# A transformer layer over sixteen batch elements: rotary causal attention, squared-ReLU MLP and spike-rate outputs

A Trainium2 kernel in raw Bass, and a series of changes to it. Each change is traced through the code, then its result is given.

The kernel walks over 16 batch elements in overlapping intervals, each a list of 18 steps with five places, and every engine but the sync engine follows tables such as `T_AT`, `QK_AT`, `MLP_AT` and `O_AT` to decide what it issues at a place. The tensor engine issues transposes, query/key, value, score, MLP and output products into PSUM banks such as `proj_bank` and the two `fc_bank` banks. ScalarE, VectorE and GpSimd evacuate, rotate, square, split into high and low parts and turn the MLP results in `y_sb` into spike rates added to `rs`, while the sync engine issues loads and stores. No order between engines is implicit: producers increment named semaphores and consumers wait for counts, mostly computed from the batch index, the item or the half.

## The inputs

The reference program's inputs, by name, type and shape:

~~~text
L0_attn_x: float32 [16, 1024, 256]
L0_attn_Wq: float32 [256, 256]
L0_attn_bq: float32 [256]
L0_attn_Wk: float32 [256, 256]
L0_attn_bk: float32 [256]
L0_attn_Wv: float32 [256, 256]
L0_attn_bv: float32 [256]
L0_attn_Wo: float32 [256, 256]
L0_attn_bo: float32 [256]
L0_attn_token_positions: int32 [512]
L0_ffn_W_fc: float32 [1024, 256]
L0_ffn_W_proj: float32 [256, 1024]
~~~

## The kernel

This version passes the check below. Parts that the changes do not touch are left out, as marked.

~~~python
from contextlib import ExitStack
import numpy as np
import concourse.bass as bass
from concourse import mybir
F32, F32R, BF16, I32 = mybir.dt.float32, mybir.dt.float32r, mybir.dt.bfloat16, mybir.dt.int32
ALU, ACT, AX = mybir.AluOpType, mybir.ActivationFunctionType, mybir.AxisListType
P = 128
B, S, D = 16, 1024, 256
H, DK, F = 16, 16, 1024
NF = DK // 2
THETA, LN_EPS, SCALE = 10000.0, 1e-5, 1.0 / DK ** 0.5
BETA, THRESHOLD, STEPS = 0.9, 1.0, 5
NT = S // P
G = 512
NG = S // G
KD = D // P
NFT = F // P
NTILE = H // 2
NQUAD = H // 4
VW = DK + 1
MASKED = -1e30
BOUND_HALF = 131 / 256
HEADROOM = 60.0 / SCALE
GAP_LIMIT = (64.0 / SCALE + HEADROOM) / (BOUND_HALF + 0.5)
UNITS = [((0, 0),), ((1, 0), (3, 0)), ((2, 0), (6, 1)), ((0, 1),), ((4, 1),), ((5, 1), (7, 1)), ((1, 1),), ((2, 1),),
         ((3, 1),)]
assert sorted(x for u in UNITS for x in u) == [(kt, g) for kt in range(NT) for g in range(NG) if (g + 1) * G > kt * P]
NU = len(UNITS)
NUNIT = NQUAD * NU
NSLOT = 2
NSTEP = NUNIT // 2
NFC = NG * NFT
HB = 4
T2 = G // 2
NTG = S // T2
ITEMS_OF_GROUP = NFT // 2
assert NTG * ITEMS_OF_GROUP == NFC
CARRIED = 2
def first_query(kt, g):
    return max(kt * P, g * G)
def width(kt, g):
    return (g + 1) * G - first_query(kt, g)
def column(n, seg):
    return sum(width(*x) for x in UNITS[n % NU][:seg])
assert all(column(n, len(UNITS[n])) == G for n in range(NU))
def diagonals(n):
    return [column(n, seg) for seg, (kt, g) in enumerate(UNITS[n % NU]) if kt // (G // P) == g]
RUNS = {2: ((0, 0), (1, 0), (1, 1), (2, 0)), 3: ((3, 0), (4, 0)), 4: ((5, 0), (5, 1), (6, 0)), 5: ((7, 0), (8, 0), (2, 1)),
        6: ((9, 0), (10, 0), (10, 1), (11, 0)), 7: ((12, 0), (13, 0)), 8: ((14, 0), (14, 1), (15, 0)),
        9: ((16, 0), (17, 0), (11, 1))}
RUN_AT = {n + h * NSTEP // 2: [(u + 2 * NU * h, seg) for u, seg in run] for h in range(2) for n, run in RUNS.items()}
WEIGHED = [x for n in sorted(RUN_AT) for x in RUN_AT[n]]
NSEG = len(WEIGHED)
assert len(set(WEIGHED)) == NSEG == NQUAD * sum(map(len, UNITS))
LAST_RUN = RUN_AT.pop(NSTEP)
BUFFER = (0, 1, 2, 3, 4, 0, 1, 3, 4, 0, 1, 2, 3, 0, 1, 0, 3, 0, 1, 0, 2, 3, 4, 0, 1, 3, 4, 0, 1, 2, 3, 0, 1, 0, 3, 1)
NPB = 1 + max(BUFFER)
BEFORE = [max(m for m in range(n - NUNIT, n) if BUFFER[m % NUNIT] == BUFFER[n]) for n in range(NUNIT)]
WEIGHED_BY = [1 + max(n for n, (m, seg) in enumerate(WEIGHED) if m == u) for u in range(NUNIT)]
GROUP_END = {}
for place, (u, seg) in enumerate(WEIGHED):
    GROUP_END[u // NU, UNITS[u % NU][seg][1]] = place + 1
GROUP_START = [0] + list(GROUP_END.values())[:-1]
assert list(GROUP_END) == [(q, g) for q in range(NQUAD) for g in range(NG)]
NUMER_AT = {n: end for n, run in RUN_AT.items() for end in GROUP_END if WEIGHED[GROUP_END[end] - 1] == run[-1]}
NUMER_AT[0] = (NQUAD - 1, NG - 1)
assert len(NUMER_AT) == NQUAD * NG
MASKS_BEFORE = [sum(bool(diagonals(m)) for m in range(n)) for n in range(NUNIT + 1)]
NMASK = MASKS_BEFORE[-1]
PLACES = 5
VALUES_AT = {(0, 0): ((0, 0),), (0, 3): ((0, 1), (1, 0)), (1, 0): ((1, 1),), (1, 3): ((2, 0),), (1, 4): ((2, 1),)}
VALUES_BARE = {(0, 0): ((0, 0),), (0, 3): ((0, 1),), (1, 3): ((2, 0),), (1, 4): ((2, 1),)}
TAKE_V_AT = {(0, 3): (0,), (1, 0): (1,), (1, 4): (2, 3)}
TAKE_V_BARE = {(0, 3): (0, 1), (1, 4): (2, 3)}
T_AT = {2: (0, 1, 2), 3: (3,)}
QK_AT = {(2, 4): (0, 0), (3, 1): (0, 1), (3, 3): (1, 0), (4, 0): (1, 1), (4, 3): (2, 0), (5, 0): (2, 1),
         (5, 3): (3, 0), (6, 0): (3, 1)}
ROTATE_AT = {at: u for at, (u, turn) in QK_AT.items() if turn}
SUM_QK_AT = {(3, 2): 0, (4, 2): 1, (5, 2): 2, (6, 2): 3}
PLANE_AT = {(3, 4): 0, (4, 4): 1, (5, 4): 2, (6, 4): 3}
SQUARE_AT = {(4, 2): 0, (5, 2): 1, (6, 2): 2, (7, 2): 3}
LOW_QK_AT = {(7, 2): 3}
O_AT = {4: 0, 5: 1, 6: 2, 7: 3}
NORM_AT = 8
NORM_PAIR = 4 * NORM_AT + 2
MLP_AT = {(6, 3): (0,), (7, 0): (1,), (7, 4): (2,), (8, 2): (3, 4), (8, 4): (5, 6), (9, 3): (7, 8), (10, 0): (9,),
          (10, 3): (10,), (11, 0): (11, 12), (11, 3): (13, 14), (12, 0): (15,), (12, 3): (16,), (13, 0): (17,),
          (13, 3): (18,), (14, 0): (19, 20), (14, 3): (21, 22), (15, 0): (23,), (15, 3): (24,),
          (16, 0): (25,), (16, 3): (26,), (17, 0): (27, 28), (17, 3): (29,)}
MLP_FIRST = {(6, 4): (0,), (7, 0): (1,), (8, 0): (2,), (8, 2): (3, 4), (9, 0): (5,), (9, 3): (6,), (9, 4): (7,),
             (10, 0): (8,), (10, 1): (9,), (10, 4): (10,), (11, 0): (11,), (11, 3): (12,), (11, 4): (13,),
             (12, 0): (14,), (12, 3): (15,), (12, 4): (16,), (13, 0): (17,)}
MLP_FINAL = {(4, 0): (0,), (4, 3): (1,), (8, 0): (2,), (8, 3): (3,), (9, 0): (4,), (9, 3): (5,), (10, 0): (6,),
             (10, 1): (7,), (11, 0): (8,), (11, 3): (9,), (12, 0): (10,), (12, 3): (11,), (13, 0): (12,),
             (13, 3): (13,), (14, 0): (14,), (14, 3): (15,), (15, 0): (16,), (15, 3): (17,)}
Y_AT, Y_FIRST = {(10, 0): 0, (13, 0): 1, (16, 0): 2}, {(10, 1): 0, (13, 0): 1}
Y_FINAL = {(11, 3): 2, (15, 3): 3}
Y_CARRIED_AT = (1, 0)
for table, count in ((MLP_AT, 2 * (NFC - 1)), (MLP_FIRST, 2 * (NFT + 1)), (MLP_FINAL, 2 * (NFT + 1))):
    assert sorted(sum(table.values(), ())) == list(range(count))
def expanded_by(turn):
    return (0, 1) if turn == 1 else (turn // 2 + 1,) if turn % 2 else ()
def expanded_at(turns, n_items):
    return {at: x for at, m in turns.items() if (x := tuple(i for t in m for i in expanded_by(t) if i < n_items))}
RELU_AT = {**expanded_at(MLP_AT, NFC), (7, 0): (0,), (7, 3): (1,)}
RELU_FIRST = {**expanded_at(MLP_FIRST, NFT), (7, 0): (0,), (7, 3): (1,)}
RELU_FINAL = {at: tuple(i + NFT for i in x) for at, x in expanded_at(MLP_FINAL, NFT).items()}
for table, items in ((RELU_AT, range(NFC)), (RELU_FIRST, range(NFT)), (RELU_FINAL, range(NFT, NFC))):
    assert sorted(sum(table.values(), ())) == list(items)
def mlp_of(first, final):
    return MLP_FIRST if first else MLP_FINAL if final else MLP_AT
def relu_of(first, final):
    return RELU_FIRST if first else RELU_FINAL if final else RELU_AT
def y_of(first, final):
    return Y_FIRST if first else Y_FINAL if final else Y_AT
INVERT_LAST, DIVIDE_LAST, INVERT_AT, DIVIDE_AT = (1, 3), (3, 0), (11, 0), (14, 0)
SPIKES_HERE = {(8, 3): (0, 0), (8, 4): (0, 1), (9, 1): (0, 2), (9, 2): (0, 3), (9, 3): (0, 4), (9, 4): (0, 5),
               (10, 2): (1, 0), (10, 3): (1, 1), (10, 4): (1, 2), (11, 1): (1, 3), (11, 2): (1, 4), (11, 3): (1, 5)}
SPIKES_NEXT = {(14, 1): (0, 0), (14, 2): (0, 1), (14, 3): (0, 2), (14, 4): (0, 3), (15, 1): (0, 4), (15, 2): (0, 5),
               (15, 3): (1, 0), (15, 4): (1, 1), (16, 1): (1, 2), (16, 2): (1, 3), (16, 3): (1, 4), (17, 1): (1, 5)}
SPIKES_FINAL = {(16, 0): 0, (17, 0): 1}
BIAS_HERE_AT, BIAS_NEXT_AT = {(8, 2): (0,), (10, 2): (1,)}, {(14, 2): (0,), (15, 4): (1,)}
STATS_AT = {(10, 3): range(0, 4), (11, 4): range(4, 8)}
VAR_AT, ROOT_AT = (11, 4), (12, 0)
XN_AT, XN_FIRST = {(16, 4): range(0, 4), (17, 4): range(4, 8)}, {(13, 4): range(NT)}
def spike_thresholds():
    f = np.float32
    def count(y):
        mem, spikes = f(0), 0
        for _ in range(STEPS):
            reset = f(mem - f(THRESHOLD) > 0)
            mem = f(f(f(BETA) * mem + y) - reset * f(THRESHOLD))
            spikes += bool(mem - f(THRESHOLD) > 0)
        return spikes
# ... lines 135 to 143 left out
def layer_kernel(nc, x, wqk, bqk, wv, bv, wfc, wproj, wo, bo, tables, consts, selectors, out):
    edges = spike_thresholds()
    with ExitStack() as ctx:
        KB = 1024
        def here():
            return (nc.sbuf_base + 31) // 32 * 32
        def sb(name, shape, dt=F32):
            return ctx.enter_context(nc.sbuf_tensor(name, shape, dt))
        def over(name, shape, dt, at):
            return nc.alloc_sbuf_tensor_at(name, shape, dt, offset=at)
# ... lines 154 to 194 left out
        sel_in = over("sel_in", [P, 5 * H], F32, probs_at + 8 * KB)
        bv_rep = over("bv_rep", [P, KD, P], F32, probs_at + 16 * KB)
        const = sb("const", [P, 2 * P])
        ident, causal = const[:, 0:P], const[:, P:2 * P]
# ... lines 199 to 201 left out
        bqk_sb, neg_bqk = sb("bqk_sb", [P, 4]), sb("neg_bqk", [P, 4])
        bv_sb, bo_sb = sb("bv_sb", [P, KD]), sb("bo_sb", [P, D])
        stats = sb("stats", [P, NT, 6])
        mean, var, mean_gap, rstd = (sb(n, [P, NT]) for n in ("mean", "var", "mean_gap", "rstd"))
# ... lines 206 to 209 left out
        flag = sb("flag", [1, 1], I32)
        recip_dram = nc.dram_tensor("recip_dram", [KD, H // KD, S], F32, kind="Internal").ap()
        qk_dram = nc.dram_tensor("qk_dram", [B, 2, 2, 2, P, S], F32, kind="Internal").ap()
        shift_dram = nc.dram_tensor("shift_dram", [B, 2, NTILE, S], F32, kind="Internal").ap()
        acc_dram = nc.dram_tensor("acc_dram", [B, S, D], F32, kind="Internal").ap()
        pair = [ctx.enter_context(nc.psum_tensor(f"pair{i}", [P, 2, G], F32)) for i in range(4)]
        pv_bank = pair[2][:, 0, :]
        proj_bank, fc_bank = pair[2][:, 1, :], (pair[3][:, 0, :], pair[3][:, 1, :])
        v_bank = (fc_bank[0], fc_bank[1], fc_bank[0], fc_bank[1])
        xT_bank = (proj_bank, fc_bank[0], fc_bank[1], proj_bank)
        qk_bank = fc_bank
        o_bank = (proj_bank, proj_bank, proj_bank, proj_bank)
        end_bank = (fc_bank[0], fc_bank[1], proj_bank, pair[0][:, 0, :])
        norm_bank, first_norm_bank = pair[0][:, 0, :], pair[1][:, 0, :]
        bias_bank = pair[0][:, 0, 0:D]
        def sem(name):
            return ctx.enter_context(nc.semaphore(name))
        w_in = [sem(f"w_in_{n}") for n in ("qk", "v", "fc", "proj")]
        w_hi, w_lo = ([sem(f"w_{part}_{n}") for n in ("qk", "v", "fc", "proj")] for part in ("hi", "lo"))
        warm = sem("warm")
        consts_in, table_in, bias_in, wo_in = sem("consts_in"), sem("table_in"), sem("bias_in"), sem("wo_in")
        cleared, consts_done = sem("cleared"), sem("consts_done")
        bias_rep, bias_ps, bias_done = sem("bias_rep"), sem("bias_ps"), sem("bias_done")
        x_in = sem("x_in")
        stats_done, var_done = sem("stats_done"), sem("var_done")
# ... lines 235 to 242 left out
        v_turn, qk_turn, fc_turn, proj_turn = sem("v_turn"), sem("qk_turn"), sem("fc_turn"), sem("proj_turn")
        wo_ps, out_done = sem("wo_ps"), sem("out_done")
        fin_in = [sem(f"fin_in{n}") for n in range(4)]
        out_sent = [sem(f"out_sent{n}") for n in range(4)]
# ... lines 247 to 264 left out
        NMAX = H * NT
        QMAX = NMAX // NQUAD
        RING_DMAS = 2 * 3 * 2 + 1
        stood = sem("stood")
        def alone(eng, s, value):
            eng.wait_ge(s, value)
            eng.sem_inc(stood, 1)
        block = ctx.enter_context(nc.Block())
        def items_before(b, again):
            return (b + 1) * NFC - (0 if again else NFT)
        def halves_before(b, again):
            return (b + 1) * NG - (0 if again else 1)
        def copies_before(b, again):
            return halves_before(b, again) * 2
        def first_item(b, first, final, again):
            return 0 if first else items_before(b, again) - (NFT if final else 0)
        def half_of(b, g, first, final, again):
            return g if first else halves_before(b, again) + g - (1 if final else 0)
        @block.sync
        def _(sp):
            def rows(t, d):
                return t[d].rearrange("(t p) d -> p t d", p=P)
# ... lines 287 to 297 left out
            def load_x(nb, d):
                alone(sp, norm_ps, nb + 1)
                sp.dma_start(xn[:, :, :], rows(x, d)).then_inc(x_in, 16)
# ... lines 301 to 317 left out
            def load_ring(b, d, quad, used):
                if used is not None:
                    alone(sp, scores_ps, used)
                ring(d, quad, ring_in[quad % 2])
            def store_shift(d, landed):
                for g in range(NG):
                    sp.dma_start(shift_dram[d].rearrange("h t s -> (h t) s")[:, g * G:(g + 1) * G],
                                 shift[g * H:(g + 1) * H, :].bitcast(F32)).then_inc(landed, 16)
# ... lines 326 to 330 left out
            def store_acc(b, d, g, a, again):
                alone(sp, acc_done, (b * 2 + g + again) * 2 + a + 1)
                sp.dma_start(rows(acc_dram, d)[:, 4 * g + 2 * a:4 * g + 2 * a + 2, :], rs[a][:, :, :]
                             ).then_inc(acc_out[a], 16)
# ... lines 335 to 339 left out
            def store_back():
                for a in range(2):
                    alone(sp, acc_done, B * 4 + a + 1)
                    sp.dma_start(rows(out, 0)[:, 4 + 2 * a:6 + 2 * a, :], rs[a][:, :, :]).then_inc(acc_out[a], 16)
# ... lines 344 to 349 left out
            def store_out(b, d, n):
                alone(sp, out_done, b * 4 + n + 1)
                sp.dma_start(rows(out, d)[:, 2 * n:2 * n + 2, :], fin[n][:, :, :]).then_inc(out_sent[n], 16)
# ... lines 353 to 374 left out
            def exact(nb, d):
# ... lines 376 to 382 left out
                ring(d, 0, exact_ring[0])
            def interval(b, att, last, more, norm, final=False, again=False, x_at=None):
                nb = b + 1
                d, nd = (b - B, nb - B) if again else (b, nb)
# ... lines 387 to 463 left out
        def _(pool):
            def chained(ins):
                ins.then_inc(ln_step, 1)
# ... lines 467 to 473 left out
            LN_OPS = 5
# ... lines 475 to 488 left out
            def low_weight(n):
                hi, lo, whole = ((wfc_hi, wfc_lo, wfc_in), (wproj_hi, wproj_lo, wproj_in))[n - 2]
                pool.wait_ge(w_hi[n], 1)
                pool.tensor_tensor(lo[:, :, :], whole[:, :, :], hi[:, :, :].bitcast(F32), ALU.subtract).then_inc(w_lo[n], 1)
# ... lines 493 to 497 left out
            def sum_qk(nb, u):
                pool.wait_ge(rot_done, nb * 4 + u + 1)
                pool.tensor_tensor(rot[u % 2][:, :, :], rot[u % 2][:, :, :], rot_b[u % 2][:, :, :], ALU.add
                                   ).then_inc(rot_sum, 1)
            def widest_gap():
                alone(pool, gap_done, B)
                pool.partition_all_reduce(gap_all[:, :], gap[:, :], NG * H, bass.bass_isa.ReduceOp.max
                                          ).then_inc(gap_max, 1)
            def h_low(item, i):
                pool.wait_ge(h_hi_done, item + i + 1)
                pool.tensor_tensor(h_lo[i % HB][:, :], h_sq[i % HB][:, :], h_hi[i % HB][:, :].bitcast(F32),
                                   ALU.subtract).then_inc(h_lo_done, 1)
            def mask(b, n):
# ... lines 511 to 515 left out
                ins.then_inc(mask_done, 1)
            def interval(b, att, last, more, norm, first=False, final=False, again=False):
                nb = b + 1
                item = first_item(b, first, final, again)
# ... lines 520 to 558 left out
        def _(act):
            def high_xT(tb, n):
                g, k = n // 2, n % 2
                act.wait_ge(xT_ps, tb * 4 + n + 1)
                act.activation(xT_hi[:, k, g * G:(g + 1) * G], xT_bank[n], ACT.Copy).then_inc(xT_hi_done, 1)
            def plane_qk(nb, u):
# ... lines 565 to 567 left out
                act.activation(planes[u % 2][:, :, :], rot[u % 2][:, :, :], ACT.Copy).then_inc(plane_hi, 1)
            def square_qk(nb, u, tb):
                act.wait_ge(rot_sum, nb * 4 + u + 1)
                if u == 0:
                    act.wait_ge(xT_ps, tb * 4 + 4)
                act.activation(squares[:, u, :, :], rot[u % 2][:, :, :], ACT.Square).then_inc(sq_done, 1)
            def take_v(b, n):
                act.wait_ge(v_ps, b * 4 + n + 1)
                act.activation(v_sb[:, 2 * n:2 * n + 2, :, 0:DK], v_bank[n].rearrange(
                    "p (t h d) -> p t h d", t=2, d=DK), ACT.Copy).then_inc(v_copied, 1)
            def rectify(nb, item, i):
# ... lines 579 to 590 left out
                act.wait_ge(fc_ps, item + i + 1)
                act.activation(h_sq[i % HB][:, :], fc_bank[i % 2], ACT.Relu).then_inc(relu_done, 1)
            def weigh(b, n, pr, last):
                before = BEFORE[n]
# ... lines 595 to 600 left out
            def high_weight(n):
                hi, whole = ((wqk_hi, wqk_in), (wv_hi, wv_in), (wfc_hi, wfc_in), (wproj_hi, wproj_in))[n]
                act.wait_ge(w_in[n], 16)
                act.activation(hi[:, :, :], whole[:, :, :], ACT.Copy).then_inc(w_hi[n], 1)
            def interval(b, att, last, more, norm, first=False, final=False, again=False):
                nb = b + 1
                tb = nb + again
# ... lines 608 to 647 left out
        def _(dve):
            def low_weight(n):
                hi, lo, whole = ((wqk_hi, wqk_lo, wqk_in), (wv_hi, wv_lo, wv_in))[n]
                dve.wait_ge(w_hi[n], 1)
                dve.tensor_tensor(lo[:, :, :], whole[:, :, :], hi[:, :, :].bitcast(F32), ALU.subtract).then_inc(w_lo[n], 1)
            def small_constants():
                dve.wait_ge(consts_in, 16 * 3)
                dve.tensor_copy(sel[:, :], sel_in[:, :]
                                ).then_inc(consts_done, 1)
                dve.tensor_scalar(neg_bqk[:, :], bqk_sb[:, :], -1.0, None, ALU.mult).then_inc(consts_done, 1)
                dve.memset(gap[:, :], 0.0).then_inc(gap_clear, 1)
            def replicate_bias():
# ... lines 660 to 663 left out
            def whole_bias():
                dve.wait_ge(bias_ps, 1)
                dve.tensor_tensor(bo_sb[:, :], bo_sb[:, :], bias_bank, ALU.add).then_inc(bias_done, 1)
            def statistics(xb, t):
                if t == 0:
                    dve.wait_ge(x_in, xb * 16 + 16)
                dve.bn_stats(stats[:, t, :], xn[:, t, :]).then_inc(stats_done, 1)
            def variance(xb):
# ... lines 672 to 677 left out
                dve.tensor_tensor(mean_gap[:, :], mean_gap[:, :], mean_gap[:, :], ALU.mult).then_inc(vec_step, 1)
                dve.tensor_scalar(mean[:, :], mean[:, :], 0.5, None, ALU.mult).then_inc(vec_step, 1)
                dve.tensor_scalar(var[:, :], var[:, :], 1.0 / D, LN_EPS, ALU.mult, ALU.add).then_inc(vec_step, 1)
                dve.wait_ge(vec_step, base + 6)
                dve.scalar_tensor_tensor(var[:, :], mean_gap[:, :], 0.25, var[:, :], ALU.mult, ALU.add
                                         ).then_inc(var_done, 1)
            def normalise(xb, t):
                dve.wait_ge(rstd_done, xb + 1)
                dve.tensor_scalar(xn[:, t, :], xn[:, t, :], mean[:, t:t + 1], rstd[:, t:t + 1],
                                  ALU.subtract, ALU.mult).then_inc(xn_done, 1)
            def low_xT(tb, n):
                g, k = n // 2, n % 2
                cols = slice(g * G, (g + 1) * G)
                dve.wait_ge(xT_hi_done, tb * 4 + n + 1)
                dve.tensor_tensor(xT_lo[:, k, cols], xT_bank[n], xT_hi[:, k, cols].bitcast(F32),
                                  ALU.subtract).then_inc(xT_lo_done, 1)
            def rotate(nb, u, eo, used):
                g, is_k = u // 2, u % 2
                cos, sin = (table[:, n, g * G:(g + 1) * G] for n in range(2))
                part, part_b = rot[u % 2], rot_b[u % 2]
                bias = bqk_sb[:, 2 * is_k + eo:2 * is_k + eo + 1]
                neg_bias = neg_bqk[:, 2 * is_k + 1:2 * is_k + 2]
                bank = qk_bank[eo]
                dve.wait_ge(qk_ps, nb * 8 + 2 * u + eo + 1)
                if eo == 0:
                    if u < 2 and used is not None:
                        dve.wait_ge(proj_done, used)
                    if u >= 2:
                        dve.wait_ge(plane_lo, nb * 4 + u - 1)
                        dve.wait_ge(sq_done, nb * 4 + u - 1)
                    dve.scalar_tensor_tensor(part[:, 0, :], bank, bias, cos, ALU.add, ALU.mult)
                    dve.scalar_tensor_tensor(part[:, 1, :], bank, bias, sin, ALU.add, ALU.mult).then_inc(rot_even, 1)
                else:
                    if u >= 2:
                        dve.wait_ge(planes_out[u % 2], (nb * 2 + 1) * 2 * 16)
                    dve.scalar_tensor_tensor(part_b[:, 0, :], bank, neg_bias, sin, ALU.subtract, ALU.mult, reverse0=True)
                    dve.scalar_tensor_tensor(part_b[:, 1, :], bank, bias, cos, ALU.add, ALU.mult).then_inc(rot_done, 1)
            def low_qk(nb, u):
                dve.wait_ge(plane_hi, nb * 4 + u + 1)
                dve.tensor_tensor(rot_b[u % 2][:, :, :].bitcast(F32R), rot[u % 2][:, :, :], planes[u % 2][:, :, :].bitcast(F32), ALU.subtract
                                  ).then_inc(plane_lo, 1)
            def invert(b, k):
                dve.wait_ge(denom_in, (b * NQUAD + 2 * k + 2) * 16)
                dve.reciprocal(denom[:, :], denom[:, :]).then_inc(recip_done, 1)
            def divide(b, k):
                dve.wait_ge(numer_in[k], (b + 1) * 2 * 4 * 16)
                dve.wait_ge(recip_in, (b * KD + k + 1) * 16)
                dve.tensor_tensor(attn[:, k, :], attn[:, k, :], recip_rows[:, :], ALU.mult).then_inc(attn_done, 1)
            def finish(b, n, banks=o_bank):
                dve.wait_ge(fin_in[n], b * 16 + 16)
                dve.wait_ge(wo_ps, b * 4 + n + 1)
                dve.tensor_tensor(fin[n][:, :, :], banks[n].rearrange("p (t d) -> p t d", d=D), fin[n][:, :, :], ALU.add
                                  ).then_inc(out_done, 1)
            def bound(nb, bank):
                STEPS_HERE = 5
# ... lines 733 to 740 left out
                dve.wait_ge(bound_step, base + 5)
                dve.tensor_scalar(k_low[:, :], k_max[:, :], -HEADROOM / BOUND_HALF, None, ALU.add).then_inc(low_done, 1)
                dve.wait_ge(gap_clear, 1)
                dve.wait_ge(gap_done, nb)
# ... lines 745 to 749 left out
            def raise_flag():
                dve.wait_ge(gap_max, 1)
                dve.tensor_scalar(flag[:, :], gap_all[0:1, :], GAP_LIMIT, None, ALU.is_gt).then_inc(flag_done, 1)
            def exact(nb, d):
                flat = pair[0][:, :, :].rearrange("p a q -> p (a q)")
# ... lines 755 to 768 left out
            def activate_h(item, i):
                dve.wait_ge(relu_done, item + i + 1)
                sq, hi = h_sq[i % HB][:, :], h_hi[i % HB][:, :]
                dve.tensor_tensor(sq, sq, sq, ALU.mult).then_inc(sq_h, 1)
                dve.wait_ge(sq_h, item + i + 1)
                dve.tensor_copy(hi, sq).then_inc(h_hi_done, 1)
            def spikes(half, added, a, s, biased=None):
                base = (half * 2 + a) * STEPS
                y = y_sb[:, a, :]
                if s == 0:
                    dve.wait_ge(y_copied, half * 2 + a + 1)
                    dve.wait_ge(acc_done, added)
                    dve.tensor_scalar(count[:, :], y, edges[s], None, ALU.is_gt).then_inc(spike_step, 1)
                elif s < STEPS:
                    dve.wait_ge(spike_step, base + s)
                    dve.scalar_tensor_tensor(count[:, :], y, edges[s], count[:, :], ALU.is_gt, ALU.add
                                             ).then_inc(spike_step, 1)
                else:
                    if biased is None:
                        dve.wait_ge(rs_in[a], (B * 2 + 1) * 16)
                    else:
                        dve.wait_ge(rs_biased, biased)
                    dve.wait_ge(spike_step, base + STEPS)
                    dve.scalar_tensor_tensor(
                        rs[a][:, :, :], count[:, :].rearrange("p (t d) -> p t d", d=D), 1.0 / STEPS,
                        rs[a][:, :, :], ALU.mult, ALU.add).then_inc(acc_done, 1)
            def take_y(items, group):
                dve.wait_ge(proj_done, items)
                dve.tensor_copy(y_sb[:, group % 2, :], proj_bank).then_inc(y_copied, 1)
            def take_numer(b, quad, g, last):
                dve.wait_ge(pv_done, b * NSEG + GROUP_END[quad, g])
                if g == 0 and quad % 2 == 0 and (last or quad):
                    dve.wait_ge(numer_in[0 if quad else 1], (b * 2 + quad) * 4 * 16)
                    dve.wait_ge(denom_in, (b * NQUAD + quad) * 16)
                dve.tensor_copy(numer[quad % 2][:, g * G:(g + 1) * G], pv_bank).then_inc(numer_done, 1)
            def interval(b, att, last, more, norm, first=False, final=False, again=False, bare=False):
                nb = b + 1
                tb = nb + again
                item = first_item(b, first, final, again)
                expanded, y_at = relu_of(first, final), y_of(first, final)
                for at in ((n, place) for n in range(NSTEP) for place in range(PLACES)):
                    n, place = at
                    if att and (last or again) and at == Y_CARRIED_AT:
                        take_y(items_before(b, again), NTG - 1)
                    if (more or final) and at in y_at:
                        take_y(item + (y_at[at] + 1) * ITEMS_OF_GROUP, y_at[at])
                    if last and at == (0, 2):
                        take_numer(b - 1, *NUMER_AT[n], last)
                    for m in T_AT.get(n, ()) if place == 2 and (more or final) else ():
                        low_xT(tb, m)
                    if att and n and place == 2 and n in NUMER_AT:
                        take_numer(b, *NUMER_AT[n], last)
                    if last and at == INVERT_LAST:
                        invert(b - 1, 1)
                    if last and at == DIVIDE_LAST:
                        divide(b - 1, 1)
                    if more and at in ROTATE_AT:
                        u = ROTATE_AT[at]
                        if first and u == 0:
                            dve.wait_ge(table_in, 16)
                            dve.wait_ge(consts_done, 2)
                        rotate(nb, u, 0, items_before(b, again) if att else None)
                        if u:
                            low_qk(nb, u - 1)
                        rotate(nb, u, 1, None)
                    if last and place == 2 and n in O_AT:
                        finish(b - 1, O_AT[n])
                    if more and at in LOW_QK_AT:
                        low_qk(nb, LOW_QK_AT[at])
                    if more and at == (NORM_AT, 2):
                        bound(nb, first_norm_bank if first else norm_bank)
                        if first:
                            replicate_bias()
                    for i in expanded.get(at, ()) if more or final else ():
                        activate_h(item, i)
                    if att and at == INVERT_AT:
                        invert(b, 0)
                    if att and at == DIVIDE_AT:
                        divide(b, 0)
                    if att and at in SPIKES_HERE:
                        a, s = SPIKES_HERE[at]
                        added, biased = (b * 2 + 1 + again) * 2 + a, b * 4 + 2 + a + 1
                        if not bare:
                            spikes(halves_before(b, again) - 1, added, a, s, biased)
                        elif s == STEPS:
                            alone(dve, rs_biased, biased)
                            dve.sem_inc(acc_done, 1)
                    if final and at in SPIKES_FINAL:
                        a = SPIKES_FINAL[at]
                        for s in range(STEPS + 1):
                            spikes(half_of(b, 1, first, final, again), B * 4 + a, a, s)
                    if more and at in SPIKES_NEXT:
                        a, s = SPIKES_NEXT[at]
                        spikes(half_of(b, 0, first, final, again), (nb * 2 + again) * 2 + a, a, s, nb * 4 + a + 1)
                    if norm:
                        for t in STATS_AT.get(at, ()):
                            statistics(nb + 1, t)
                        if at == VAR_AT:
                            variance(nb + 1)
                        for t in (XN_FIRST if first else XN_AT).get(at, ()):
                            normalise(nb + 1, t)
                    if first and at == (12, 4):
# ... lines 871 to 910 left out
        def _(pe):
            def split_product(bank, parts):
                for n, (lhsT, rhs) in enumerate(parts):
                    ins = pe.matmul(bank, lhsT, rhs, start=n == 0, stop=n == len(parts) - 1)
                return ins
            def half_rows(turn):
                return slice(turn % 2 * P // 2, (turn % 2 + 1) * P // 2)
            def transpose(b, tb, n, att, again):
                g, k = n // KD, n % KD
                pe.wait_ge(xn_done, tb * NT + 4 * g + 4)
                if n == 0 and att:
                    pe.wait_ge(y_copied, halves_before(b, again) * 2)
                elif n < 3 and att:
                    pe.wait_ge(v_copied, b * 4 + n + 2)
                elif n == 3:
                    pe.wait_ge(xT_lo_done, tb * 4 + 1)
                for t in range(4):
                    ins = pe.transpose(xT_bank[n][:, t * P:(t + 1) * P], xn[:, 4 * g + t, k * P:(k + 1) * P], ident)
                ins.then_inc(xT_ps, 1)
            def query_key(nb, u, turn, tb):
                g, is_k = u // 2, u % 2
                cols = slice(g * G, (g + 1) * G)
                if turn:
                    pe.wait_ge(qk_turn, nb * 4 + u + 1)
                elif u == 0:
                    pe.wait_ge(xT_lo_done, tb * 4 + 3)
                else:
                    pe.wait_ge(rot_done, nb * 4 + u)
                    if u == 2:
                        pe.wait_ge(xT_lo_done, tb * 4 + 4)
                terms = [(w, x, k) for k in range(KD) for w, x in ((wqk_hi, xT_hi), (wqk_lo, xT_hi), (wqk_hi, xT_lo))]
                for n, (w, x, k) in enumerate(terms):
# ... lines 943 to 951 left out
            PART = 12
# ... lines 953 to 958 left out
            def expand_part(i, turn, n):
                g, f, k, term = i // ITEMS_OF_GROUP, 2 * (i % ITEMS_OF_GROUP) + n // 6, n // 3 % KD, n % 3
                rows, m, a = half_rows(i + turn), slice(f * P, (f + 1) * P), n // 6
                w, x = ((wfc_hi, xT_hi), (wfc_lo, xT_hi), (wfc_hi, xT_lo))[term]
                return pe.matmul(fc_bank[i % 2][:, a * T2:(a + 1) * T2], w[rows, k, m], x[rows, k, g * T2:(g + 1) * T2],
                                 start=turn == 0 and n == 0, stop=turn == 1 and n == PART - 1, skip_group_check=True)
            def contract_part(i, turn, n):
# ... lines 966 to 973 left out
            def await_values(b, m, turn, again):
                if turn:
                    pe.wait_ge(v_turn, b * 4 + m + 1)
                elif m < 2:
                    pe.wait_ge(relu_done, items_before(b, again) - 1 + m)
                else:
                    pe.wait_ge(v_copied, b * 4 + m - 1)
            def await_expand(nb, item, i, turn, first, final):
                i0 = NFT if final else 0
                if turn:
                    pe.wait_ge(fc_turn, item + i + 1)
                elif i > i0 + 1:
                    pe.wait_ge(relu_done, item + i - 1)
                elif final:
                    pe.wait_ge(xT_lo_done, nb * 4 + 4)
                elif i == 0:
                    pe.wait_ge(rot_even, nb * 4 + 4)
                else:
                    pe.wait_ge(rot_done, nb * 4 + 4)
            def await_contract(item, i, turn, out=None, copied=None):
                if turn:
                    pe.wait_ge(proj_turn, item + i + 1)
                    return
                if out is not None:
                    pe.wait_ge(out_done, out)
                if copied is not None and i % ITEMS_OF_GROUP == 0:
                    pe.wait_ge(y_copied, copied + i // ITEMS_OF_GROUP)
                pe.wait_ge(h_lo_done, item + i + 1)
# ... lines 1002 to 1008 left out
            def values_and_contract(b, m, turn, again):
                item, i = items_before(b, again) - NFC, NFC - CARRIED + m
                await_values(b, m, turn, again)
                await_contract(item, i, turn)
                for n in range(PART):
                    value, y = value_part(m, turn, n), contract_part(i, turn, n)
                value.then_inc(v_ps if turn else v_turn, 1)
                y.then_inc(proj_done if turn else proj_turn, 1)
# ... lines 1017 to 1023 left out
            def expand_and_contract(nb, item, i, j, turn, out, copied, first, final):
                await_expand(nb, item, i, turn, first, final)
                await_contract(item, j, turn, out, copied)
                for n in range(PART):
                    h, y = expand_part(i, turn, n), contract_part(j, turn, n)
                h.then_inc(fc_ps if turn else fc_turn, 1)
                y.then_inc(proj_done if turn else proj_turn, 1)
            def contract_alone(item, j, turn):
                await_contract(item, j, turn)
                for n in range(PART):
                    y = contract_part(j, turn, n)
                y.then_inc(proj_done if turn else proj_turn, 1)
            def mlp_turn(b, nb, item, t, last, first, final, again):
                i0, end, k, turn = NFT if final else 0, NFT if first else NFC, t // 2, t % 2
                if k == 0:
                    if first and turn == 0:
                        pe.wait_ge(w_lo[2], 1)
                    expand_together(nb, item, i0, turn, first, final)
                elif i0 + k + 1 < end:
                    if first and t == 2:
                        pe.wait_ge(w_lo[3], 1)
                    out = (b - 1) * 4 + 4 if last and k == 1 else None
                    copied = copies_before(b, again) - (NTG // 2 if final else 0) if not first else 0 if k > 1 else None
                    expand_and_contract(nb, item, i0 + k + 1, i0 + k - 1, turn, out, copied, first, final)
                else:
                    contract_alone(item, i0 + k - 1, turn)
            def multiply_out(bank, b, n):
                for a in range(2):
                    t = 2 * n + a
                    ins = split_product(bank[:, a * D:(a + 1) * D],
                                        [(attn[:, k, t * P:(t + 1) * P], wo_sb[:, k, :]) for k in range(KD)])
                ins.then_inc(wo_ps, 1)
            def output(b, n):
                if n == 0:
                    pe.wait_ge(attn_done, (b + 1) * KD)
                    pe.wait_ge(xT_lo_done, (b + 2) * 4 + 4)
                else:
                    pe.wait_ge(out_done, b * 4 + n)
                multiply_out(o_bank[n], b, n)
            def norms(nb, bank):
                pe.wait_ge(rot_done, nb * 4 + 4)
                pe.wait_ge(sq_done, nb * 4 + 4)
                for rows, w, u, first, end in (
                        (0, by_one[0], 0, True, False), (32, by_one_twice, 1, True, True), (64, by_one[1], 3, True, True),
                        (0, by_one[1], 2, False, True)):
                    for eo in range(2):
                        ins = pe.matmul(bank[rows:rows + 32, :], w, squares[:, u, eo, :], start=first and eo == 0,
                                        stop=end and eo == 1, skip_group_check=True)
                ins.then_inc(norm_ps, 1)
# ... lines 1073 to 1096 left out
            def scores(b, n, pr, last, bounded):
# ... lines 1098 to 1113 left out
                ins.then_inc(scores_ps, 1)
            def weigh(b, place, last):
                n, seg = WEIGHED[place]
                quad, (kt, g) = n // NU, UNITS[n % NU][seg]
# ... lines 1118 to 1130 left out
            def run(b, segments, last):
                for x in segments:
                    weigh(b, WEIGHED.index(x), last)
            def interval(b, att, last, more, norm, first=False, final=False, again=False):
                nb = b + 1
                tb = nb + again
                item = first_item(b, first, final, again)
                turns = mlp_of(first, final)
                carried = last or again
                values_at = VALUES_AT if carried else VALUES_BARE
                for at in ((n, place) for n in range(NSTEP) for place in range(PLACES)):
                    n, place = at
                    if att and place != 2:
                        scores(b, 2 * n + place // 3, place % 3, last, more)
                    for m in T_AT.get(n, ()) if place == 2 and (more or final) else ():
                        transpose(b, tb, m, att, again)
                    if last and at == (0, 2):
                        run(b - 1, LAST_RUN, last)
                    if att and place == 2 and n in RUN_AT:
                        run(b, RUN_AT[n], last)
                    if more and at == (NORM_AT, 2):
                        if att:
                            pe.wait_ge(exp_done, b * 2 * NUNIT + NORM_PAIR - NSLOT + 1)
                        norms(nb, first_norm_bank if first else norm_bank)
                    if last and place == 2 and n in O_AT:
                        output(b - 1, O_AT[n])
                    for m, turn in values_at.get(at, ()) if att else ():
                        if carried and m < CARRIED:
                            values_and_contract(b, m, turn, again)
                        else:
                            values_together(b, m, turn, again)
                    if more and at in QK_AT:
                        u, turn = QK_AT[at]
                        if first and (u, turn) == (0, 0):
                            pe.wait_ge(w_lo[0], 1)
                        query_key(nb, u, turn, tb)
                    for t in turns.get(at, ()) if more or final else ():
                        mlp_turn(b, nb, item, t, last, first, final, again)
                    if first and at == (12, 4):
                        pe.wait_ge(wo_in, 16)
                        pe.wait_ge(bias_rep, KD)
                        split_product(bias_bank, [(bv_rep[:, k, :], wo_sb[:, k, :]) for k in range(KD)]
                                      ).then_inc(bias_ps, 1)
            def last_output(b):
                run(b, LAST_RUN, True)
                pe.wait_ge(attn_done, (b + 1) * KD)
                for n in range(4):
                    multiply_out(end_bank[n], b, n)
            pe.wait_ge(consts_in, 16 * 3)
            interval(-1, False, False, True, True, first=True)
# ... lines 1181 to 1199 left out
def rotary_tables():
    inv_freq = (np.float32(1.0) / np.float32(THETA) ** (np.arange(0, DK, 2, dtype=np.float32) / np.float32(DK))).astype(np.float32)
    angles = np.arange(S, dtype=np.float32)[None, :] * inv_freq[:, None]
    rows = np.tile(np.repeat(np.arange(NF), NTILE), 2)
    return np.stack([np.cos(angles), np.sin(angles)]).astype(np.float32)[:, rows, :]
# ... lines 1205 to 1213 left out
def kernel(**inputs):
# ... lines 1215 to 1236 left out
    for name, v in laid.items():
        v = np.ascontiguousarray(v)
        arrays[f"in_{name}"] = v
        args.append(nc.dram_tensor(f"in_{name}", v.shape, mybir.dt.from_np(v.dtype), kind="ExternalInput").ap())
    args.append(nc.dram_tensor("out", (B, S, D), F32, kind="ExternalOutput").ap())
# ... lines 1242 to 1245 left out
~~~

## The check

Each version is built for the chip and then run in the instruction-level simulator with its race detector on. The run must end, and the outputs must be finite and agree with the reference within bounds. A version can fail by a data race (a PSUM bank conflict among them), a semaphore race, a deadlock, NaN or inf, wrong values, a read of memory that it has not written, or a refusal by the build. The simulator fills memory that was never written with NaN and refuses most reads of bytes that still belong to an earlier tile.

## Change 1, to the kernel above

~~~diff
--- before.py
+++ after.py
@@ -90,11 +90,11 @@
 MLP_FIRST = {(6, 4): (0,), (7, 0): (1,), (8, 0): (2,), (8, 2): (3, 4), (9, 0): (5,), (9, 3): (6,), (9, 4): (7,),
              (10, 0): (8,), (10, 1): (9,), (10, 4): (10,), (11, 0): (11,), (11, 3): (12,), (11, 4): (13,),
              (12, 0): (14,), (12, 3): (15,), (12, 4): (16,), (13, 0): (17,)}
-MLP_FINAL = {(4, 0): (0,), (4, 3): (1,), (8, 0): (2,), (8, 3): (3,), (9, 0): (4,), (9, 3): (5,), (10, 0): (6,),
-             (10, 1): (7,), (11, 0): (8,), (11, 3): (9,), (12, 0): (10,), (12, 3): (11,), (13, 0): (12,),
-             (13, 3): (13,), (14, 0): (14,), (14, 3): (15,), (15, 0): (16,), (15, 3): (17,)}
+MLP_FINAL = {(3, 4): (0,), (4, 0): (1,), (4, 4): (2,), (5, 0): (3,), (5, 4): (4,), (6, 0): (5,), (6, 4): (6,),
+             (7, 0): (7,), (8, 3): (8,), (9, 0): (9,), (9, 3): (10,), (10, 0): (11,), (10, 3): (12,), (10, 4): (13,),
+             (11, 0): (14,), (11, 3): (15,), (12, 0): (16,), (12, 3): (17,)}
 Y_AT, Y_FIRST = {(10, 0): 0, (13, 0): 1, (16, 0): 2}, {(10, 1): 0, (13, 0): 1}
-Y_FINAL = {(11, 3): 2, (15, 3): 3}
+Y_FINAL = {(9, 0): 2, (12, 3): 3}
 Y_CARRIED_AT = (1, 0)
 for table, count in ((MLP_AT, 2 * (NFC - 1)), (MLP_FIRST, 2 * (NFT + 1)), (MLP_FINAL, 2 * (NFT + 1))):
     assert sorted(sum(table.values(), ())) == list(range(count))
@@ -118,6 +118,8 @@
                (10, 2): (1, 0), (10, 3): (1, 1), (10, 4): (1, 2), (11, 1): (1, 3), (11, 2): (1, 4), (11, 3): (1, 5)}
 SPIKES_NEXT = {(14, 1): (0, 0), (14, 2): (0, 1), (14, 3): (0, 2), (14, 4): (0, 3), (15, 1): (0, 4), (15, 2): (0, 5),
                (15, 3): (1, 0), (15, 4): (1, 1), (16, 1): (1, 2), (16, 2): (1, 3), (16, 3): (1, 4), (17, 1): (1, 5)}
+SPIKES_HERE_FINAL = {(4, 0): (0, 0), (4, 3): (0, 1), (5, 0): (0, 2), (5, 3): (0, 3), (6, 0): (0, 4), (6, 3): (0, 5),
+                     (7, 0): (1, 0), (7, 3): (1, 1), (8, 0): (1, 2), (8, 3): (1, 3), (8, 4): (1, 4), (9, 2): (1, 5)}
 SPIKES_FINAL = {(16, 0): 0, (17, 0): 1}
 BIAS_HERE_AT, BIAS_NEXT_AT = {(8, 2): (0,), (10, 2): (1,)}, {(14, 2): (0,), (15, 4): (1,)}
 STATS_AT = {(10, 3): range(0, 4), (11, 4): range(4, 8)}
@@ -219,6 +221,7 @@
         xT_bank = (proj_bank, fc_bank[0], fc_bank[1], proj_bank)
         qk_bank = fc_bank
         o_bank = (proj_bank, proj_bank, proj_bank, proj_bank)
+        final_o_bank = (fc_bank[1], fc_bank[0], fc_bank[1], fc_bank[0])
         end_bank = (fc_bank[0], fc_bank[1], proj_bank, pair[0][:, 0, :])
         norm_bank, first_norm_bank = pair[0][:, 0, :], pair[1][:, 0, :]
         bias_bank = pair[0][:, 0, 0:D]
@@ -832,7 +835,7 @@
                             low_qk(nb, u - 1)
                         rotate(nb, u, 1, None)
                     if last and place == 2 and n in O_AT:
-                        finish(b - 1, O_AT[n])
+                        finish(b - 1, O_AT[n], final_o_bank if final else o_bank)
                     if more and at in LOW_QK_AT:
                         low_qk(nb, LOW_QK_AT[at])
                     if more and at == (NORM_AT, 2):
@@ -845,8 +848,9 @@
                         invert(b, 0)
                     if att and at == DIVIDE_AT:
                         divide(b, 0)
-                    if att and at in SPIKES_HERE:
-                        a, s = SPIKES_HERE[at]
+                    here = SPIKES_HERE_FINAL if final else SPIKES_HERE
+                    if att and at in here:
+                        a, s = here[at]
                         added, biased = (b * 2 + 1 + again) * 2 + a, b * 4 + 2 + a + 1
                         if not bare:
                             spikes(halves_before(b, again) - 1, added, a, s, biased)
@@ -984,6 +988,8 @@
                     pe.wait_ge(fc_turn, item + i + 1)
                 elif i > i0 + 1:
                     pe.wait_ge(relu_done, item + i - 1)
+                    if final and 3 <= i - i0 < 7:
+                        pe.wait_ge(out_done, (nb - 2) * 4 + i - i0 - 2)
                 elif final:
                     pe.wait_ge(xT_lo_done, nb * 4 + 4)
                 elif i == 0:
@@ -1042,7 +1048,7 @@
                 elif i0 + k + 1 < end:
                     if first and t == 2:
                         pe.wait_ge(w_lo[3], 1)
-                    out = (b - 1) * 4 + 4 if last and k == 1 else None
+                    out = (b - 1) * 4 + 4 if last and k == 1 and not final else None
                     copied = copies_before(b, again) - (NTG // 2 if final else 0) if not first else 0 if k > 1 else None
                     expand_and_contract(nb, item, i0 + k + 1, i0 + k - 1, turn, out, copied, first, final)
                 else:
@@ -1053,6 +1059,11 @@
                     ins = split_product(bank[:, a * D:(a + 1) * D],
                                         [(attn[:, k, t * P:(t + 1) * P], wo_sb[:, k, :]) for k in range(KD)])
                 ins.then_inc(wo_ps, 1)
+            def final_output(b, n):
+                if n == 0:
+                    pe.wait_ge(attn_done, (b + 1) * KD)
+                pe.wait_ge(relu_done, items_before(b + 1, False) - NFT + NFT + n + 2)
+                multiply_out(final_o_bank[n], b, n)
             def output(b, n):
                 if n == 0:
                     pe.wait_ge(attn_done, (b + 1) * KD)
@@ -1153,7 +1164,7 @@
                             pe.wait_ge(exp_done, b * 2 * NUNIT + NORM_PAIR - NSLOT + 1)
                         norms(nb, first_norm_bank if first else norm_bank)
                     if last and place == 2 and n in O_AT:
-                        output(b - 1, O_AT[n])
+                        (final_output if final else output)(b - 1, O_AT[n])
                     for m, turn in values_at.get(at, ()) if att else ():
                         if carried and m < CARRIED:
                             values_and_contract(b, m, turn, again)
~~~

In the final interval the change moves the MLP turns and spike steps earlier and puts the output product into the two `fc_bank` banks. Two things are to be checked: whether `expand_part` and `final_output` take turns on each `fc_bank` bank through `relu_done` and `out_done`, and whether `rs_biased` can reach each `spikes` wait placed by `SPIKES_HERE_FINAL` without needing later vector work.

The final interval has `b` = 15, `item` = 240 and `i0` = 8. `final_output` for `n` = 0 to 3 awaits `relu_done` 250 to 253, which are items 9 to 12 in banks 1, 0, 1, 0, the order of `final_o_bank`. Their expansions end at `(4, 0)`, `(5, 0)`, `(6, 0)` and `(7, 0)`, each ahead of its product at place 2 of steps 4 to 7. Items 11 to 14 reuse those banks after `out_done` 57 to 60. The turns on each bank are ordered both ways.

`SPIKES_HERE_FINAL` puts `(0, 5)` at `(6, 3)`. There `spikes` awaits `rs_biased` at 15 * 4 + 2 + 0 + 1 = 63. `BIAS_HERE_AT` places that half's bias at `(8, 2)`; the line that adds it is GpSimd's and is left out above. Ahead of it, `RELU_FINAL` lists item 12 at `(7, 0)`, where GpSimd's `h_low` awaits `h_hi_done` 253. That increment is VectorE's `activate_h` for item 12, also at `(7, 0)`, behind `(6, 3)` in its queue.

So VectorE waits for GpSimd's 63rd bias and GpSimd waits for VectorE's 253rd `h_hi`. The entry `(9, 2): (1, 5)` closes a like circle through item 14 at `(10, 0)`, but `(6, 3)` comes first.

Verdict: it deadlocks.

Result: the version deadlocked.

~~~text
DeadlockException: Deadlock detected!
simulate(): machine quiescent with 22 timeline(s) still parked — deadlock:
  Core 0: DVE waits for PL, PL waits for DVE.
  The program has branches, so an instruction said to be still to come may never run.
  Core 0: DVE is stuck at I-6080 (EventSemaphore, just before kernel.py:795): rs_biased (Sem189) is 62 and must be >= 63. PL I-2446 (TensorTensor, kernel.py:499) would add 1, but comes 5 instructions after I-2439, where PL is stuck; 5 more instructions would add to it.
  Core 0: PL is stuck at I-2439 (TensorTensor, kernel.py:511): h_hi_done (Sem179) is 252 and must be >= 253. DVE I-6085 (TensorCopy, kernel.py:777) would add 1, but comes 3 instructions after I-6080, where DVE is stuck; 19 more instructions would add to it.
[cut]
~~~

## Change 2, to the kernel above

~~~diff
--- before.py
+++ after.py
@@ -118,6 +118,8 @@
                (10, 2): (1, 0), (10, 3): (1, 1), (10, 4): (1, 2), (11, 1): (1, 3), (11, 2): (1, 4), (11, 3): (1, 5)}
 SPIKES_NEXT = {(14, 1): (0, 0), (14, 2): (0, 1), (14, 3): (0, 2), (14, 4): (0, 3), (15, 1): (0, 4), (15, 2): (0, 5),
                (15, 3): (1, 0), (15, 4): (1, 1), (16, 1): (1, 2), (16, 2): (1, 3), (16, 3): (1, 4), (17, 1): (1, 5)}
+SPIKES_HERE_FINAL = {(4, 0): (0, 0), (4, 3): (0, 1), (5, 0): (0, 2), (5, 3): (0, 3), (6, 0): (0, 4), (8, 3): (0, 5),
+                     (9, 1): (1, 0), (9, 2): (1, 1), (10, 1): (1, 2), (10, 2): (1, 3), (11, 1): (1, 4), (11, 2): (1, 5)}
 SPIKES_FINAL = {(16, 0): 0, (17, 0): 1}
 BIAS_HERE_AT, BIAS_NEXT_AT = {(8, 2): (0,), (10, 2): (1,)}, {(14, 2): (0,), (15, 4): (1,)}
 STATS_AT = {(10, 3): range(0, 4), (11, 4): range(4, 8)}
@@ -219,6 +221,7 @@
         xT_bank = (proj_bank, fc_bank[0], fc_bank[1], proj_bank)
         qk_bank = fc_bank
         o_bank = (proj_bank, proj_bank, proj_bank, proj_bank)
+        final_o_bank = (fc_bank[1], fc_bank[0], fc_bank[1], fc_bank[0])
         end_bank = (fc_bank[0], fc_bank[1], proj_bank, pair[0][:, 0, :])
         norm_bank, first_norm_bank = pair[0][:, 0, :], pair[1][:, 0, :]
         bias_bank = pair[0][:, 0, 0:D]
@@ -832,7 +835,7 @@
                             low_qk(nb, u - 1)
                         rotate(nb, u, 1, None)
                     if last and place == 2 and n in O_AT:
-                        finish(b - 1, O_AT[n])
+                        finish(b - 1, O_AT[n], final_o_bank if final else o_bank)
                     if more and at in LOW_QK_AT:
                         low_qk(nb, LOW_QK_AT[at])
                     if more and at == (NORM_AT, 2):
@@ -845,8 +848,9 @@
                         invert(b, 0)
                     if att and at == DIVIDE_AT:
                         divide(b, 0)
-                    if att and at in SPIKES_HERE:
-                        a, s = SPIKES_HERE[at]
+                    here = SPIKES_HERE_FINAL if final else SPIKES_HERE
+                    if att and at in here:
+                        a, s = here[at]
                         added, biased = (b * 2 + 1 + again) * 2 + a, b * 4 + 2 + a + 1
                         if not bare:
                             spikes(halves_before(b, again) - 1, added, a, s, biased)
@@ -984,6 +988,8 @@
                     pe.wait_ge(fc_turn, item + i + 1)
                 elif i > i0 + 1:
                     pe.wait_ge(relu_done, item + i - 1)
+                    if final and 3 <= i - i0 < 7:
+                        pe.wait_ge(out_done, (nb - 2) * 4 + i - i0 - 2)
                 elif final:
                     pe.wait_ge(xT_lo_done, nb * 4 + 4)
                 elif i == 0:
@@ -1042,7 +1048,7 @@
                 elif i0 + k + 1 < end:
                     if first and t == 2:
                         pe.wait_ge(w_lo[3], 1)
-                    out = (b - 1) * 4 + 4 if last and k == 1 else None
+                    out = (b - 1) * 4 + 4 if last and k == 1 and not final else None
                     copied = copies_before(b, again) - (NTG // 2 if final else 0) if not first else 0 if k > 1 else None
                     expand_and_contract(nb, item, i0 + k + 1, i0 + k - 1, turn, out, copied, first, final)
                 else:
@@ -1053,6 +1059,11 @@
                     ins = split_product(bank[:, a * D:(a + 1) * D],
                                         [(attn[:, k, t * P:(t + 1) * P], wo_sb[:, k, :]) for k in range(KD)])
                 ins.then_inc(wo_ps, 1)
+            def final_output(b, n):
+                if n == 0:
+                    pe.wait_ge(attn_done, (b + 1) * KD)
+                pe.wait_ge(relu_done, items_before(b + 1, False) - NFT + NFT + n + 2)
+                multiply_out(final_o_bank[n], b, n)
             def output(b, n):
                 if n == 0:
                     pe.wait_ge(attn_done, (b + 1) * KD)
@@ -1153,7 +1164,7 @@
                             pe.wait_ge(exp_done, b * 2 * NUNIT + NORM_PAIR - NSLOT + 1)
                         norms(nb, first_norm_bank if first else norm_bank)
                     if last and place == 2 and n in O_AT:
-                        output(b - 1, O_AT[n])
+                        (final_output if final else output)(b - 1, O_AT[n])
                     for m, turn in values_at.get(at, ()) if att else ():
                         if carried and m < CARRIED:
                             values_and_contract(b, m, turn, again)
~~~

The change gives the final interval its own spike table, `SPIKES_HERE_FINAL`, and moves its output product to `final_o_bank`, leaving `MLP_FINAL` and `Y_FINAL` as they are. Two things are to be checked: whether each `relu_done` count awaited in `final_output` comes from expansions the tensor engine issues earlier, and whether `rs_biased` can reach the counts that `spikes` awaits at its new places.

The final interval has `b` = 15, and 248 items are rectified before it. `O_AT` issues `final_output` for `n` = 0 at `(4, 2)`, where it awaits `relu_done` 250, that is, items 8 and 9. `MLP_FINAL` has turn 0 at `(4, 0)` and turn 1 at `(4, 3)`. `expanded_by(1)` gives both first items to turn 1, and `expand_part` closes its sums with `stop=turn == 1`. ScalarE's `rectify` awaits `fc_ps` 249 and 250 for them.

The tensor engine therefore stops at `(4, 2)` for two increments that depend on its own turn at `(4, 3)`, later in its queue. `relu_done` stays 248, `wo_ps` stays 56, and VectorE's `finish` waits for 57. GpSimd's `h_low` waits for `h_hi_done` 249. The products at `(5, 2)`, `(6, 2)` and `(7, 2)` have the same fault, with items 10 to 12 expanded at steps 8 to 10, but `n` = 0 is met first.

`rs_biased` 63 and 64 are awaited at `(8, 3)` and `(11, 2)`, after the bias places `(8, 2)` and `(10, 2)` of `BIAS_HERE_AT`. That place closes no circle, yet neither wait is reached.

Verdict: it deadlocks.

Result: the version deadlocked.

~~~text
DeadlockException: Deadlock detected!
simulate(): machine quiescent with 32 timeline(s) still parked — deadlock:
  core 0 I-1033: parked on SemWait { wait: SyncWait { sync_type: semaphore, id: 150, ant_name: Some("out_done"), wait_mode: sem_ge_imm, wait_value: Some(57), wait_reg: None }, receive_overhead_ns: 0 }
  core 0 I-13610: parked on DeviceAcquire { device: Engine { engine: PE, component: WAIT_STAGE }, role: OTHER, parts: DeviceParts { mask: 65535, mode: 0 } }
  core 0 I-13610: parked on SemWait { wait: SyncWait { sync_type: semaphore, id: 177, ant_name: Some("relu_done"), wait_mode: sem_ge_imm, wait_value: Some(250), wait_reg: None }, receive_overhead_ns: 29 }
  core 0 I-13611: parked on DeviceAcquire { device: Engine { engine: PE, component: WAIT_STAGE }, role: OTHER, parts: DeviceParts { mask: 65535, mode: 0 } }
[cut]
~~~

## Change 3, to the kernel above

~~~diff
--- before.py
+++ after.py
@@ -90,11 +90,11 @@
 MLP_FIRST = {(6, 4): (0,), (7, 0): (1,), (8, 0): (2,), (8, 2): (3, 4), (9, 0): (5,), (9, 3): (6,), (9, 4): (7,),
              (10, 0): (8,), (10, 1): (9,), (10, 4): (10,), (11, 0): (11,), (11, 3): (12,), (11, 4): (13,),
              (12, 0): (14,), (12, 3): (15,), (12, 4): (16,), (13, 0): (17,)}
-MLP_FINAL = {(4, 0): (0,), (4, 3): (1,), (8, 0): (2,), (8, 3): (3,), (9, 0): (4,), (9, 3): (5,), (10, 0): (6,),
-             (10, 1): (7,), (11, 0): (8,), (11, 3): (9,), (12, 0): (10,), (12, 3): (11,), (13, 0): (12,),
-             (13, 3): (13,), (14, 0): (14,), (14, 3): (15,), (15, 0): (16,), (15, 3): (17,)}
+MLP_FINAL = {(3, 4): (0,), (4, 0): (1,), (4, 4): (2,), (5, 0): (3,), (5, 4): (4,), (6, 0): (5,), (6, 4): (6,),
+             (7, 0): (7,), (8, 3): (8,), (9, 0): (9,), (9, 3): (10,), (10, 0): (11,), (10, 3): (12,), (10, 4): (13,),
+             (11, 0): (14,), (11, 3): (15,), (12, 0): (16,), (12, 3): (17,)}
 Y_AT, Y_FIRST = {(10, 0): 0, (13, 0): 1, (16, 0): 2}, {(10, 1): 0, (13, 0): 1}
-Y_FINAL = {(11, 3): 2, (15, 3): 3}
+Y_FINAL = {(9, 0): 2, (12, 3): 3}
 Y_CARRIED_AT = (1, 0)
 for table, count in ((MLP_AT, 2 * (NFC - 1)), (MLP_FIRST, 2 * (NFT + 1)), (MLP_FINAL, 2 * (NFT + 1))):
     assert sorted(sum(table.values(), ())) == list(range(count))
@@ -118,6 +118,8 @@
                (10, 2): (1, 0), (10, 3): (1, 1), (10, 4): (1, 2), (11, 1): (1, 3), (11, 2): (1, 4), (11, 3): (1, 5)}
 SPIKES_NEXT = {(14, 1): (0, 0), (14, 2): (0, 1), (14, 3): (0, 2), (14, 4): (0, 3), (15, 1): (0, 4), (15, 2): (0, 5),
                (15, 3): (1, 0), (15, 4): (1, 1), (16, 1): (1, 2), (16, 2): (1, 3), (16, 3): (1, 4), (17, 1): (1, 5)}
+SPIKES_HERE_FINAL = {(4, 0): (0, 0), (4, 3): (0, 1), (5, 0): (0, 2), (5, 3): (0, 3), (6, 0): (0, 4), (8, 3): (0, 5),
+                     (9, 1): (1, 0), (9, 2): (1, 1), (10, 1): (1, 2), (10, 2): (1, 3), (11, 1): (1, 4), (11, 2): (1, 5)}
 SPIKES_FINAL = {(16, 0): 0, (17, 0): 1}
 BIAS_HERE_AT, BIAS_NEXT_AT = {(8, 2): (0,), (10, 2): (1,)}, {(14, 2): (0,), (15, 4): (1,)}
 STATS_AT = {(10, 3): range(0, 4), (11, 4): range(4, 8)}
@@ -219,6 +221,7 @@
         xT_bank = (proj_bank, fc_bank[0], fc_bank[1], proj_bank)
         qk_bank = fc_bank
         o_bank = (proj_bank, proj_bank, proj_bank, proj_bank)
+        final_o_bank = (fc_bank[1], fc_bank[0], fc_bank[1], fc_bank[0])
         end_bank = (fc_bank[0], fc_bank[1], proj_bank, pair[0][:, 0, :])
         norm_bank, first_norm_bank = pair[0][:, 0, :], pair[1][:, 0, :]
         bias_bank = pair[0][:, 0, 0:D]
@@ -832,7 +835,7 @@
                             low_qk(nb, u - 1)
                         rotate(nb, u, 1, None)
                     if last and place == 2 and n in O_AT:
-                        finish(b - 1, O_AT[n])
+                        finish(b - 1, O_AT[n], final_o_bank if final else o_bank)
                     if more and at in LOW_QK_AT:
                         low_qk(nb, LOW_QK_AT[at])
                     if more and at == (NORM_AT, 2):
@@ -845,8 +848,9 @@
                         invert(b, 0)
                     if att and at == DIVIDE_AT:
                         divide(b, 0)
-                    if att and at in SPIKES_HERE:
-                        a, s = SPIKES_HERE[at]
+                    here = SPIKES_HERE_FINAL if final else SPIKES_HERE
+                    if att and at in here:
+                        a, s = here[at]
                         added, biased = (b * 2 + 1 + again) * 2 + a, b * 4 + 2 + a + 1
                         if not bare:
                             spikes(halves_before(b, again) - 1, added, a, s, biased)
@@ -984,6 +988,8 @@
                     pe.wait_ge(fc_turn, item + i + 1)
                 elif i > i0 + 1:
                     pe.wait_ge(relu_done, item + i - 1)
+                    if final and 3 <= i - i0 < 7:
+                        pe.wait_ge(out_done, (nb - 2) * 4 + i - i0 - 2)
                 elif final:
                     pe.wait_ge(xT_lo_done, nb * 4 + 4)
                 elif i == 0:
@@ -1042,7 +1048,7 @@
                 elif i0 + k + 1 < end:
                     if first and t == 2:
                         pe.wait_ge(w_lo[3], 1)
-                    out = (b - 1) * 4 + 4 if last and k == 1 else None
+                    out = (b - 1) * 4 + 4 if last and k == 1 and not final else None
                     copied = copies_before(b, again) - (NTG // 2 if final else 0) if not first else 0 if k > 1 else None
                     expand_and_contract(nb, item, i0 + k + 1, i0 + k - 1, turn, out, copied, first, final)
                 else:
@@ -1053,6 +1059,11 @@
                     ins = split_product(bank[:, a * D:(a + 1) * D],
                                         [(attn[:, k, t * P:(t + 1) * P], wo_sb[:, k, :]) for k in range(KD)])
                 ins.then_inc(wo_ps, 1)
+            def final_output(b, n):
+                if n == 0:
+                    pe.wait_ge(attn_done, (b + 1) * KD)
+                pe.wait_ge(relu_done, items_before(b + 1, False) - NFT + NFT + n + 2)
+                multiply_out(final_o_bank[n], b, n)
             def output(b, n):
                 if n == 0:
                     pe.wait_ge(attn_done, (b + 1) * KD)
@@ -1153,7 +1164,7 @@
                             pe.wait_ge(exp_done, b * 2 * NUNIT + NORM_PAIR - NSLOT + 1)
                         norms(nb, first_norm_bank if first else norm_bank)
                     if last and place == 2 and n in O_AT:
-                        output(b - 1, O_AT[n])
+                        (final_output if final else output)(b - 1, O_AT[n])
                     for m, turn in values_at.get(at, ()) if att else ():
                         if carried and m < CARRIED:
                             values_and_contract(b, m, turn, again)
~~~

In the final interval the change moves MLP turns, `take_y` and spike steps earlier and puts the output product into `final_o_bank`. Two things are to be checked: whether the waits on `relu_done` and `out_done` let `final_output` and `expand_part` share the `fc_bank` banks in issue order, and whether `spikes` has finished with each half of `y_sb` before `take_y` refills it.

The final interval has `b` = 15, `item` = 240 and `i0` = 8, and item `i` expands into `fc_bank[i % 2]`. Items 8 and 9 end at `(4, 0)`, and items 10, 11, 12 at `(5, 0)`, `(6, 0)`, `(7, 0)`. `final_output` runs at place 2 of steps 4 to 7 and awaits `relu_done` 250 to 253: items 9 to 12, the occupants of banks 1, 0, 1, 0, which is `final_o_bank`. Each was issued earlier. Items 11 to 14 start at `(5, 4)`, `(6, 4)`, `(8, 3)`, `(9, 3)` and await `out_done` 57 to 60, which `finish` gives at `(4, 2)` to `(7, 2)`. No bank is rewritten under a reader, and none of these waits points forward. With the products out of `proj_bank`, `await_contract` needs no `out_done` there.

`y_sb[:, 0, :]` is read through `(6, 0)`. Step 5 at `(8, 3)` awaits `spike_step` 305, the completion of those reads, and `take_y` of group 2 follows at `(9, 0)`. `y_sb[:, 1, :]` is read through `(11, 1)`, step 5 at `(11, 2)` awaits 310, and group 3 is taken at `(12, 3)`. Both step 5 places follow their biases in `BIAS_HERE_AT`, at `(8, 2)` and `(10, 2)`.

Verdict: it passes the check.

Result: the version passed the check.

## Change 4, on top of change 3

~~~diff
--- before.py
+++ after.py
@@ -1164,7 +1164,7 @@
                             pe.wait_ge(exp_done, b * 2 * NUNIT + NORM_PAIR - NSLOT + 1)
                         norms(nb, first_norm_bank if first else norm_bank)
                     if last and place == 2 and n in O_AT:
-                        (final_output if final else output)(b - 1, O_AT[n])
+                        output(b - 1, O_AT[n])
                     for m, turn in values_at.get(at, ()) if att else ():
                         if carried and m < CARRIED:
                             values_and_contract(b, m, turn, again)
~~~

The change makes the tensor engine call `output` in every interval with `last` set, the final one included, in place of choosing `final_output` there. Two things are to be checked: whether the final interval's `output` writes the bank that `finish` reads for the same `n`, and whether its products in `proj_bank` stay apart from the sums that `contract_part` accumulates there.

`output` calls `multiply_out(o_bank[n], b, n)`, and every entry of `o_bank` is `proj_bank`. VectorE still calls `finish` with `final_o_bank if final else o_bank`, so in the final interval it reads `fc_bank[1]`, `fc_bank[0]`, `fc_bank[1]`, `fc_bank[0]`. `wo_ps` still counts 57 to 60, so each `finish` proceeds. At those moments the banks hold the expansions of items 9, 10, 11 and 12. For `n` = 1, item 10's hidden values are added to `fin[1]` in place of the attention product, and `store_out` sends them to rows 256 to 511 of batch element 14.

In `proj_bank`, `contract_part` sums items 8 to 11 from `(4, 4)` to `(9, 0)`. In the version it starts from, `out` is `None` in the final interval, so contraction does not wait for `out_done`. The products at `(5, 2)`, `(6, 2)` and `(7, 2)` fall inside that sum. Their `start=n == 0` matmuls cover both 256-column halves and, by the Trainium skill's "PSUM — Partial Sum Buffer", overwrite what stood there. All waits are met, so the kernel ends with batch element 14's attention output missing and one MLP group damaged.

Verdict: it gives wrong values.

Result: the version gave wrong values.

~~~text
output 0 (16, 1024, 256): relative error 2.584e-01 (under 2e-2 is asked for); farthest at (14, 383, 127): 19.77520179748535 for 1.894025444984436
~~~
